# A change to a kernel

A Trainium2 kernel in raw Bass. Each change is traced through the code before it is run; then its result is given, and at the end why.

## The kernel

This version passes the check below. Parts that the changes do not touch are left out, as marked.

~~~python
import concourse.bass as bass
from concourse import mybir
from contextlib import ExitStack
F32 = mybir.dt.float32
BF16 = mybir.dt.bfloat16
U32 = mybir.dt.uint32
ALU = mybir.AluOpType
ACT = mybir.ActivationFunctionType
AX = mybir.AxisListType
BATCH, SEQ, D = 4, 256, 128
CTX_D = 64
HEADS, HD = 16, 8
WIN = 16
P = 128
TILES = BATCH * SEQ // P
TOK = BATCH * SEQ
QT = SEQ // P
E0, F0 = 16, 512
CAP = TOK // E0
PAIRS = E0 // 2
FT = F0 // P
E1, F1 = 8, 192
HT = E1 * F1 // P
# ... lines 24 to 41 left out
HALF = HEADS // 2
# ... lines 43 to 46 left out
LW = P + WIN
# ... lines 48 to 59 left out
    def __init__(self, kind, b, name, qT, kvT, rows, w, cols, vrow, out=None, first=None):
        self.kind, self.b, self.name = kind, b, name
        self.qT, self.kvT, self.rows = qT, kvT, rows
# ... lines 63 to 68 left out
def memory(nc, ctx):
# ... lines 70 to 73 left out
    m.last_loaded = ctx.enter_context(nc.semaphore("last_loaded"))
    m.stage_sems = []
    m.dve_done, m.dve_count = ctx.enter_context(nc.semaphore("dve_done")), [0]
    def sb(name, shape, dt=F32):
        return ctx.enter_context(nc.sbuf_tensor(name, shape, dt))
    m.sb = sb
    m.bank = [ctx.enter_context(nc.psum_tensor(f"bank{i}", [P, 512], F32)) for i in range(8)]
# ... lines 81 to 86 left out
    m.rows = sb("rows", [P, len(ROWS), D])
# ... lines 88 to 91 left out
    m.fcw = sb("fcw", [P, E0 * F0])
# ... lines 93 to 95 left out
    m.arena = sb("arena", [P, 20480])
    a = m.arena
    bf = lambda lo, n: a[:, lo:lo + n].bitcast(BF16)
# ... lines 99 to 103 left out
    m.ident = sb("ident", [P, P])
    m.identb = sb("identb", [P, P], BF16)
# ... lines 106 to 118 left out
    m.hid = sb("hid", [P, 2, 512])
# ... lines 120 to 147 left out
def chain(engine, sem, count=None):
    count = [0] if count is None else count
    def link(ins):
        count[0] += 1
        ins.then_inc(sem, 1)
        engine.wait_ge(sem, count[0])
    return link
class ClassToken:
    def __init__(self, nc, m, dram, ctx):
        self.nc, self.m, self.dram = nc, m, dram
        def sem(n):
            m.stage_sems.append(nc.alloc_semaphore("pre_" + n))
            return m.stage_sems[-1]
        sb = lambda n, s, d=F32: ctx.enter_context(nc.sbuf_tensor("pre_" + n, s, d))
# ... lines 162 to 164 left out
        self.s_k, self.s_ke, self.s_v, self.s_ve, self.s_q, self.s_qe, self.s_sc, self.s_nm, self.s_ex, self.s_pn = [
            sem(n) for n in ("k", "ke", "v", "ve", "q", "qe", "sc", "nm", "ex", "pn")]
# ... lines 167 to 180 left out
    def sync(self, sp, slot):
        m, dram = self.m, self.dram
        if slot == 0:
# ... lines 184 to 189 left out
            sp.dma_start(m.rows[:, :, :].rearrange("p r d -> p (r d)"),
                         dram["rows"].to_broadcast([P, len(ROWS) * D])).then_inc(self.in_rows, 16)
# ... lines 192 to 195 left out
        if slot in S_LOADS:
            i = S_LOADS.index(slot)
            if i == 0:
                sp.wait_ge(self.m1_full, self.m1_no["cls", 1] + 1)
            if i < FC_PARTS:
                part = slice(i * E0 * F0 // FC_PARTS, (i + 1) * E0 * F0 // FC_PARTS)
                sp.dma_start(m.fcw[:, part], dram["fc1T"][:, part]).then_inc(m.fc_loaded, 16)
# ... lines 203 to 208 left out
    def gpsimd(self, pool, slot):
# ... lines 210 to 218 left out
        def select(t, keep, fill, base, cm, pattern):
            step(g.affine_select(out=t, in_=t, compare_op=keep, fill=fill, base=base,
                                 pattern=pattern, channel_multiplier=cm))
# ... lines 222 to 256 left out
    def tensor(self, pe, slot):
        m, t, B = self.m, self.nc.tensor, self.m.bank
# ... lines 259 to 262 left out
        if slot == S_CLS[0]:
            t.matmul(B[3][:, 0:BATCH], w128(m, "cls_q"), m.xT[0][:, 0:TOK:SEQ], start=True, stop=True).then_inc(self.s_q, 1)
# ... lines 265 to 270 left out
        if slot == S_CLS[1]:
# ... lines 272 to 274 left out
            for b in range(BATCH):
                t.matmul(B[3 + b // 2][0:HEADS, (b % 2) * SEQ:(b % 2 + 1) * SEQ], self.qblk[:, b, :],
                         self.kc[:, b * SEQ:(b + 1) * SEQ], start=True, stop=True).then_inc(self.s_sc, 1)
            pe.wait_ge(self.s_ve, 2)
        if slot == S_CLS[2]:
            pe.wait_ge(self.halves, len(H128) + len(H64))
            pe.wait_ge(self.m1_read, self.m1_no["cls", 0])
# ... lines 282 to 285 left out
            ins.then_inc(self.m1_full, 1)
        if slot == S_CLS[3]:
            pe.wait_ge(self.m1_read, self.m1_no["cls", 1])
# ... lines 289 to 292 left out
            ins.then_inc(self.m1_full, 1)
        if slot == S_CLS[4]:
            pe.wait_ge(self.m1_read, self.m1_no["cls", 2])
# ... lines 296 to 298 left out
            ins.then_inc(self.m1_full, 1)
    def scalar(self, act, slot):
        m, s, B = self.m, self.nc.scalar, self.m.bank
        link = chain(act, self.achain, self.act_count)
# ... lines 303 to 312 left out
        if slot == S_CLS[1] + 5:
# ... lines 314 to 317 left out
            s.copy(self.rd[:, :], self.den[:, :]).then_inc(self.s_ex, 1)
    def vector(self, dve, slot):
        m, v, B = self.m, self.nc.vector, self.m.bank
        link = chain(dve, m.dve_done, m.dve_count)
        if slot == 0:
            for side, value in ((0, 0.0), (1, BF16_ONES)):
                v.memset(m.stack_sides[:, :, side, :], value).then_inc(self.rest, 1)
# ... lines 325 to 327 left out
        if slot == S_CLS[0] + 1:
# ... lines 329 to 332 left out
            v.tensor_tensor(self.qblk[:, :, :], self.hmask[:, :].unsqueeze(1).broadcast_to([P, BATCH, HEADS]),
                            self.q4[:, :].unsqueeze(2).broadcast_to([P, BATCH, HEADS]), ALU.mult).then_inc(self.s_qe, 1)
            dve.wait_ge(self.in_rows, 16)
            for c in range(2):
                dve.wait_ge(self.s_v, 4 * c + 4)
                v.tensor_tensor(self.vc[:, 4 * c:4 * c + 4, :], B[2 + 3 * c][:, :].rearrange("p (t e) -> p t e", e=D),
                                row(m, "cls_v").unsqueeze(1).broadcast_to([P, 4, D]), ALU.add).then_inc(self.s_ve, 1)
# ... lines 340 to 348 left out
        if slot == S_CLS[1] + 6:
            dve.wait_ge(self.s_ex, 1)
            link(v.reciprocal(self.negm[:, :], self.rd[:, :]))
            v.tensor_tensor(self.pc[:, :, :], self.pc[:, :, :], self.negm[:, :].unsqueeze(2).broadcast_to([HEADS, BATCH, SEQ]),
                            ALU.mult).then_inc(self.s_pn, 1)
        if slot == S_CLS[2] + 1:
            dve.wait_ge(self.m1_full, self.m1_no["cls", 0] + 1)
            v.tensor_copy(self.pcT[:, :, :], B[7][:, 0:TILES * HEADS].rearrange("p (t h) -> p t h", h=HEADS)).then_inc(self.m1_read, 1)
        if slot == S_CLS[3] + 1:
            dve.wait_ge(self.m1_full, self.m1_no["cls", 1] + 1)
            v.tensor_tensor(self.cx[:, :, :], B[7][:, 0:BATCH * HEADS].rearrange("p (b h) -> p b h", h=HEADS),
                            self.hmask[:, :].unsqueeze(1).broadcast_to([P, BATCH, HEADS]), ALU.mult).then_inc(self.m1_read, 1)
            dve.wait_ge(self.m1_read, self.m1_no["cls", 1] + 1)
            v.tensor_reduce(self.cc[:, :], self.cx[:, :, :], AX.X, ALU.add).then_inc(self.s_cxe, 1)
        if slot == S_CLS[4] + 1:
            dve.wait_ge(self.m1_full, self.m1_no["cls", 2] + 1)
            v.tensor_tensor(m.cls_z[:, :, :], B[7][0:1, :].rearrange("p (b d) -> p b d", d=D),
                            m.x[0][0:1, 0:TILES:QT, :], ALU.add).then_inc(self.m1_read, 1)
            dve.wait_ge(self.m1_read, self.m1_no["cls", 2] + 1)
# ... lines 368 to 387 left out
S_WEIGHTS = 16 + S_X1T + 5
S_COMB = 99
# ... lines 390 to 392 left out
def stack_rest(nc, m, sem):
    for side, value in ((0, 0.0), (1, BF16_ONES)):
        nc.gpsimd.memset(m.stack_sides[:, :, side, :], value).then_inc(sem, 1)
def q_then_k(parts, a, b):
    view = parts[:, :, :, :]
    (row, _), (term, _), (half, _), _ = view.ap
    return bass.AP(view.tensor, view.offset + term * a, [[row, P], [term * (b - a) + half, 2], [1, SEQ]])
def stack_rows(m, n, h, side, rows):
    base = P // 2 * (h // HALF)
    return m.stack[n % 4][base:base + rows, h % HALF, side, :]
def keep_warm(nc, m, bank, times):
    for _ in range(times):
        nc.tensor.matmul(bank[:, :], m.identb[:, :], m.causal_qk[:, 0:4, :], start=True, stop=True)
def clear_values(nc, m, link, sem):
    v = nc.vector
    link(v.memset(m.arena[:, 16384:20480], 0.0))
# ... lines 409 to 414 left out
def attention_pipeline(nc, m, jobs, tag, max_banks, side=None, cleared=False, fill=16):
    ctx = ExitStack()
    side = side(ctx) if side else None
# ... lines 418 to 425 left out
    B = m.bank
# ... lines 427 to 433 left out
    def kept_by(engine, n, heads=HEADS):
        return (sum(e == engine for j in jobs[:n] for _, e in masked[j.kind])
# ... lines 436 to 439 left out
    m1 = sorted([(start[n] + S_OUT, "a_out", n) for n in outs] + [(start[n] + S_SHIFT, "shift", n) for n in range(NJ)]
                + [(start[n] + S_V, "v", n) for n in range(NJ)] + (side.uses if side else []))
    for uses in (m0, m1):
        assert len({slot for slot, _, _ in uses}) == len(uses), "two uses of a shared bank in one slot"
    m0_no = {(s, n): i for i, (_, s, n) in enumerate(m0)}
    m1_no = {(s, n): i for i, (_, s, n) in enumerate(m1)}
    with ctx:
        def sem(n):
            m.stage_sems.append(nc.alloc_semaphore(tag + n))
            return m.stage_sems[-1]
        m0_full, m0_read, m1_full, m1_read = sem("m0_full"), sem("m0_read"), sem("m1_full"), sem("m1_read")
        stack = [sem(f"stack{i}") for i in range(4)]
        shift = [sem(f"shift{i}") for i in range(4)]
        high_in, split, v_in = sem("high_in"), sem("split"), sem("v_in")
        max_mm, max_read, scores, exps, pv_done = sem("max_mm"), sem("max_read"), sem("scores"), sem("exps"), sem("pv_done")
        nm_split, nm_rem, nmT_in = sem("nm_split"), sem("nm_rem"), sem("nmT_in")
        ot_in, y_ready, yT_in, x1_ready, x1T_in = sem("ot_in"), sem("y_ready"), sem("yT_in"), sem("x1_ready"), sem("x1T_in")
        res_ready, var_ready, rstd_ready, veps_ready = sem("res_ready"), sem("var_ready"), sem("rstd_ready"), sem("veps_ready")
# ... lines 458 to 464 stand in the diff
        def early(slot, offset):
            return begin.index(slot - offset) if slot - offset in begin else None
        def inside(slot, offset):
            for n, first in enumerate(start):
                if 0 <= slot - offset - first < 16:
                    return n, slot - offset - first
            return None, 0
        def shift_rows(sp, n):
# ... lines 473 to 476 left out
        def stack_terms(sp, n, step):
            if step == 0:
                if n >= 4:
                    sp.wait_ge(scores, 16 * (n - 3))
                sp.wait_ge(high_in, n + 1)
            else:
                sp.wait_ge(split, TERMS * n + (4 if step == 1 else 6))
# ... lines 484 to 487 left out
        def _(sp):
            for slot in range(slots):
                if side:
                    side.sync(sp, slot)
# ... lines 492 to 494 left out
                for step, (offset, _) in enumerate(S_STACK):
# ... lines 496 to 501 left out
        def _(pool):
            g = nc.gpsimd
            two = [P, 2, SEQ]
            def splitting(n, step):
# ... lines 506 to 508 left out
                if step == 0:
                    pool.wait_ge(high_in, n + 1)
                    g.tensor_tensor(parts[:, 4], src, parts[:, 0], ALU.subtract).then_inc(split, 1)
                if step == 1:
                    g.tensor_copy(parts[:, 3:6:2, 0, :], parts[:, 0, 0:1, :].broadcast_to(two)).then_inc(split, 1)
                    g.tensor_copy(parts[:, 1:3, 1, :], parts[:, 0, 1:2, :].broadcast_to(two)).then_inc(split, 1)
                if step == 2:
                    pool.wait_ge(split, TERMS * n + 1)
                    g.tensor_copy(q_then_k(parts, 1, 3), parts[:, 4]).then_inc(split, 1)
                if step == 3:
                    g.tensor_tensor(rem, src, parts[:, 0], ALU.subtract).then_inc(split, 1)
                if step == 4:
                    pool.wait_ge(split, TERMS * n + 5)
                    g.tensor_tensor(q_then_k(parts, 2, 5), rem, parts[:, 4], ALU.subtract).then_inc(split, 1)
                    pool.wait_ge(split, TERMS * n + 6)
                if step == 5 and j.out:
                    if j.out["wait"] is not None:
                        pool.wait_ge(x1_ready, j.out["wait"])
                    t = slice(QT * j.b, QT * j.b + QT)
                    g.tensor_tensor(m.xres[:, t, :], j.out["x"][:, t, :],
                                    row(m, j.out["bias"]).unsqueeze(1).broadcast_to([P, QT, D]),
                                    ALU.add).then_inc(res_ready, 1)
                    pool.wait_ge(res_ready, out_no[n] + 1)
            windows = [0]
            def keep_window(n, h):
# ... lines 534 to 536 left out
                g.affine_select(out=first, in_=first, compare_op=ALU.is_ge, fill=0.0, base=-1,
                                pattern=[[0, WIN + 1]], channel_multiplier=1).then_inc(window, 1)
                pool.wait_ge(window, 2 * windows[0] + 1)
                g.affine_select(out=part, in_=part, compare_op=ALU.is_ge, fill=0.0, base=WIN,
                                pattern=[[-WIN, QT], [1, LW]], channel_multiplier=-1).then_inc(window, 1)
                pool.wait_ge(window, 2 * windows[0] + 2)
                g.affine_select(out=part, in_=part, compare_op=ALU.is_ge, fill=0.0, base=WIN,
                                pattern=[[WIN, QT], [-1, LW]], channel_multiplier=1).then_inc(kept, 1)
                windows[0] += 1
            def keep_past(n, h):
                pool.wait_ge(exps, 16 * n + h + 1)
                part = m.prob[h % 8].rearrange("p (k c) -> p k c", k=2)[:, :, 0:P]
                g.affine_select(out=part, in_=part, compare_op=ALU.is_ge, fill=0.0, base=0,
                                pattern=[[0, 2], [1, P]], channel_multiplier=-1).then_inc(kept, 1)
            for slot in range(slots):
# ... lines 552 to 563 left out
                if n is not None and jobs[n].out:
                    i = out_no[n]
                    pool.wait_ge(var_ready, i + 1)
                    g.tensor_scalar(m.veps[:, 0:QT], m.mv[:, 0:QT, 1], LN_EPS, None, ALU.add).then_inc(veps_ready, 1)
# ... lines 568 to 572 left out
        def _(pe):
            t = nc.tensor
            for slot in range(slots):
# ... lines 576 to 578 left out
                if n is not None and jobs[n].out:
                    u = m1_no["a_out", n]
                    if u:
                        pe.wait_ge(m1_read, u)
# ... lines 583 to 586 left out
                    ins.then_inc(m1_full, 1)
                n = early(slot, S_QK)
                if n is not None:
# ... lines 590 to 593 left out
                    if j.out_of is not None:
                        pe.wait_ge(x1T_in, j.out_of)
                    sl = slice(j.b * SEQ, (j.b + 1) * SEQ)
                    t.matmul(M0[:, 0:SEQ], j.w[0], j.qT[:, sl], start=True, stop=True)
                    t.matmul(M0[:, SEQ:2 * SEQ], j.w[1], j.kvT[0:j.rows, sl], start=True, stop=True).then_inc(m0_full, 1)
                n = at(slot, S_SHIFT)
                if n is not None:
                    u = m1_no["shift", n]
                    if u:
                        pe.wait_ge(m1_read, u)
# ... lines 604 to 607 left out
                    ins.then_inc(m1_full, 1)
                n = at(slot, S_V)
                if n is not None:
                    j = jobs[n]
                    u = m1_no["v", n]
                    if u:
                        pe.wait_ge(m1_read, u)
                    for k in range(QT):
                        lo = j.b * SEQ + k * P
                        ins = t.matmul(M1[:, k * D:(k + 1) * D], j.kvT[0:j.rows, lo:lo + P], j.w[2], start=True, stop=True)
                    ins.then_inc(m1_full, 1)
# ... lines 619 to 691 left out
                if nh is not None:
# ... lines 693 to 695 left out
                    sins.then_inc(scores, 1)
                for k in range(QT):
                    n, r = inside(slot, S_PV + k)
                    if n is not None and r % 4 == 0:
# ... lines 700 to 716 left out
                        for a, b in zip(cuts, cuts[1:]):
                            for i in range(4):
                                h = 4 * g + i
                                lo = (g // 2) * SEQ
# ... lines 721 to 727 left out
        def _(act):
            s = nc.scalar
            for slot in range(slots):
# ... lines 731 to 733 left out
                if n is not None:
                    j = jobs[n]
                    act.wait_ge(m0_full, m0_no["qk", n] + 1)
                    if n >= 2:
                        act.wait_ge(split, TERMS * (n - 1))
# ... lines 739 to 744 left out
                    s.copy(m.qkl[n % 2][:, 0], m.qk32[n % 2][:, :].rearrange("p (c t) -> p c t", c=2)).then_inc(high_in, 1)
                n = at(slot, S_SHIFT + 1)
                if n is not None:
                    act.wait_ge(m1_full, m1_no["shift", n] + 1)
                    if n >= 2:
                        act.wait_ge(shift[(n - 2) % 4], 32 * ((n - 2) // 4 + 1))
                    s.copy(m.nmT[n % 2][:, :], M1[0:2 * HEADS, 0:P].bitcast(BF16)).then_inc(m1_read, 1)
                    act.wait_ge(m1_read, m1_no["shift", n] + 1)
# ... lines 753 to 784 left out
        def _(dve):
# ... lines 786 to 791 left out
            for slot in range(slots):
# ... lines 793 to 795 left out
                if n is not None:
# ... lines 797 to 800 left out
                    for k in range(QT):
                        for u in range(2):
                            heads = m.vaug[n % 4][:, k].rearrange("p (g u j) c -> p g u j c", g=2, u=2)
                            split = lambda x: x.rearrange("p (g u j d) -> p g u j d", g=2, u=2, d=HD)[:, :, u]
# ... lines 805 to 833 left out
                if n is not None and jobs[n].out:
# ... lines 835 to 838 left out
                    ts = slice(QT * j.b, QT * j.b + QT)
# ... lines 840 to 906 left out
def expert_choice(nc, m, dram):
    with ExitStack() as ctx:
        sem = lambda n: m.ctx.enter_context(nc.semaphore("moe_" + n))
        sb = lambda n, s, d=F32: ctx.enter_context(nc.sbuf_tensor("moe_" + n, s, d))
        B = m.bank
        a = m.arena
        bf = lambda lo, n: a[:, lo:lo + n].bitcast(BF16)
# ... lines 914 to 932 left out
        pick = sb("pick", [P, TILES, E0])
# ... lines 934 to 947 left out
        hid = [m.hid[:, i, :].rearrange("p (a b c) -> p a b c", a=2, c=CAP) for i in range(2)]
# ... lines 949 to 951 left out
        w_in, fc2_in, const, pchain = sem("w_in"), sem("fc2_in"), sem("const"), sem("pchain")
# ... lines 953 to 965 left out
        def _(sp):
# ... lines 967 to 976 left out
        def _(pool):
# ... lines 978 to 1002 left out
            g.affine_select(out=esel[:, :, :, :], in_=esel[:, :, :, :], compare_op=ALU.not_equal, fill=1.0, base=0,
                            pattern=[[-2, PAIRS], [-1, 2], [0, CAP]], channel_multiplier=1).then_inc(const, 1)
            pool.wait_ge(const, 4)
            for c in range(2):
                ts = slice(4 * c, 4 * c + 4)
# ... lines 1008 to 1011 left out
        def _(pe):
# ... lines 1013 to 1101 left out
        def _(act):
# ... lines 1103 to 1124 left out
        def _(dve):
# ... lines 1126 to 1181 left out
            def gate_terms():
# ... lines 1183 to 1185 left out
                v.tensor_tensor(gl[:, :, 2, :], grem[:, :, :], gl[:, :, 1, :], ALU.subtract).then_inc(gl_ready, 1)
# ... lines 1187 to 1199 left out
            def y_terms(c):
# ... lines 1201 to 1205 left out
                v.tensor_tensor(ygl[:, 2, rs], rem, ygl[:, 1, rs], ALU.subtract).then_inc(ygl_ready, 1)
            dve.wait_ge(const, 2)
            dve.wait_ge(w_in, 80)
# ... lines 1209 to 1229 left out
            def norm_half(c):
                ts = slice(4 * c, 4 * c + 4)
# ... lines 1232 to 1238 left out
                v.tensor_scalar(m.veps[:, ts], m.mv[:, ts, 1], LN_EPS, None, ALU.add).then_inc(var_ready, 1)
# ... lines 1240 to 1247 left out
def recurrence(nc, m, dram):
    with ExitStack() as ctx:
        sem = lambda n: m.ctx.enter_context(nc.semaphore("rec_" + n))
        sb = lambda n, s, d=F32: ctx.enter_context(nc.sbuf_tensor("rec_" + n, s, d))
        B = m.bank
# ... lines 1253 to 1256 left out
        hid = [a[:, 14336:16384].rearrange("p (f t) -> p f t", f=FT), a[:, 8192:10240].rearrange("p (f t) -> p f t", f=FT)]
        sq = [m.qk32[i][:, :].rearrange("p (t d) -> p t d", d=D) for i in range(2)]
        sil = [m.hid[:, i, :] for i in range(2)]
# ... lines 1260 to 1264 left out
        ffn_mm, s_in, hid_in, out_mm, var_ready, rstd_ready, zf = [sem(n) for n in (
# ... lines 1266 to 1273 left out
        def _(sp):
            sp.dma_start(m.fcw[:, 0:4608], dram["last"]).then_inc(m.last_loaded, 16)
        @block.gpsimd
        def _(pool):
# ... lines 1278 to 1291 left out
        def _(pe):
# ... lines 1293 to 1310 left out
            def unit(u):
                c, f = divmod(u, FT)
                if u >= 3:
                    pe.wait_ge(hid_in, u - 2)
# ... lines 1315 to 1317 left out
            def product(c):
                pe.wait_ge(hid_in, FT * (c + 1))
# ... lines 1320 to 1355 left out
        def _(act):
# ... lines 1357 to 1360 left out
            def silu(u):
                act.wait_ge(ffn_mm, u + 1)
                if u >= 2:
                    act.wait_ge(hid_in, u - 1)
                s.activation(sil[u % 2], B[3 + 2 * (u % 3)][:, :], ACT.Silu, bias=col(m, f"act{u % FT}")).then_inc(s_in, 1)
# ... lines 1366 to 1379 left out
            s.activation(table[:, :], ndt[:, :], ACT.Silu).then_inc(neg, 1)
# ... lines 1381 to 1388 left out
            for c in range(2):
                act.wait_ge(xt_mm, c + 1)
                s.copy(m.xT[1][:, cols(c)], B[2 + c][:, :]).then_inc(xt_in, 1)
        @block.vector
        def _(dve):
# ... lines 1394 to 1397 left out
            def squares(x, c):
                link(v.tensor_tensor(sq[c], x[:, tiles(c), :], x[:, tiles(c), :], ALU.mult))
                link(v.tensor_reduce(m.veps[:, tiles(c)], sq[c], AX.X, ALU.add))
                v.tensor_scalar(m.veps[:, tiles(c)], m.veps[:, tiles(c)], 1.0 / D, RMS_EPS, ALU.mult, ALU.add).then_inc(ms_ready, 1)
            def scaled(x, c, count):
                dve.wait_ge(rs_ready, count)
                v.tensor_tensor(xn[:, tiles(c), :], x[:, tiles(c), :], m.rstd[:, tiles(c)].unsqueeze(2).broadcast_to([P, 4, D]),
                                ALU.mult).then_inc(xn_ready, 1)
            def scans(c):
                dve.wait_ge(p_in, c + 1)
                link(v.tensor_tensor(fg[:, cols(c)], fg[:, cols(c)], zg[:, cols(c)], ALU.mult))
                for b in range(2 * c, 2 * c + 2):
                    sl = slice(b * SEQ, (b + 1) * SEQ)
                    v.tensor_tensor_scan(h[:, sl], og[:, sl], fg[:, sl], col(m, "h0"), ALU.mult, ALU.add).then_inc(h_ready, 1)
            def gate(c):
                dve.wait_ge(sg_in, c + 1)
                link(v.scalar_tensor_tensor(out=sg[:, cols(c)], in0=B[4 + 3 * c][:, :], scalar=col(m, "yact"), in1=sg[:, cols(c)],
                                            op0=ALU.add, op1=ALU.mult))
            def gated(c):
                dve.wait_ge(y_mm, c + 1)
                v.scalar_tensor_tensor(out=yT[:, cols(c)], in0=B[c][:, :], scalar=col(m, "wy"), in1=sg[:, cols(c)],
                                       op0=ALU.add, op1=ALU.mult).then_inc(y_in, 1)
            def added(c):
                dve.wait_ge(yt_mm, c + 1)
                link(v.tensor_tensor(xr[:, tiles(c), :], by_tile(B[c][:, :]), x3[:, tiles(c), :], ALU.add))
            def residual(c):
                link(v.tensor_tensor(xr[:, tiles(c), :], xr[:, tiles(c), :], x3[:, tiles(c), :], ALU.add))
                link(v.tensor_tensor(xr[:, tiles(c), :], xr[:, tiles(c), :],
                                     row(m, "mlp_out").unsqueeze(1).broadcast_to([P, 4, D]), ALU.add))
            def hidden(u):
                c, f = divmod(u, FT)
                dve.wait_ge(s_in, u + 1)
                v.scalar_tensor_tensor(out=hid[c][:, f, :], in0=B[2 + 2 * (u % 3)][:, :],
                                       scalar=col(m, f"fc{f}"), in1=sil[u % 2], op0=ALU.add, op1=ALU.mult).then_inc(hid_in, 1)
            def norm_half(c):
                dve.wait_ge(out_mm, c + 1)
                link(v.tensor_tensor(xr[:, tiles(c), :], xr[:, tiles(c), :], by_tile(B[c][:, :]), ALU.add))
# ... lines 1435 to 1439 left out
                v.tensor_scalar(m.veps[:, tiles(c)], m.mv[:, tiles(c), 1], LN_EPS, None, ALU.add).then_inc(var_ready, 1)
            def norm_out(c):
                dve.wait_ge(rstd_ready, c + 1)
                for i in range(4 * c, 4 * c + 4):
                    link(v.tensor_scalar(m.x[1][:, i, :], xr[:, i, :], m.mv[:, i, 0:1], m.rstd[:, i:i + 1], ALU.subtract, ALU.mult))
# ... lines 1445 to 1464 left out
                hidden(u)
            norm_half(0)
            norm_out(0)
            norm_half(1)
            norm_out(1)
class Router:
    def __init__(self, nc, m, out, ctx):
        self.nc, self.m, self.out = nc, m, out
# ... lines 1473 to 1483 stand in the diff
        self.idx = sb("idx", [P, TILES, 8], U32)
        self.idxf = sb("idxf", [P, TILES, 2])
        self.iota_i = sb("iota_i", [P, E1], mybir.dt.int32)
        self.iota_e = sb("iota_e", [P, E1])
        self.w = sb("w", [P, TILES, 2])
# ... lines 1489 to 1498 stand in the diff
            ins = self.nc.tensor.matmul(bank[:, i * E1:(i + 1) * E1], self.m.xT[0][:, t * P:(t + 1) * P], self.wr[:, :],
                                        start=True, stop=True)
        return ins
    def largest(self, link, t):
        v = self.nc.vector
        link(v.max(self.top[:, t, :], self.lg[:, t, :]))
        link(v.max_index(self.idx[:, t, :], self.top[:, t, :], self.lg[:, t, :]))
    def gaps(self, link, c):
        v, ts = self.nc.vector, slice(4 * c, 4 * c + 4)
        link(v.tensor_copy(self.idxf[:, ts, :], self.idx[:, ts, 0:2]))
        v.tensor_tensor(self.w[:, ts, :], self.top[:, ts, 0:2], self.top[:, ts, 0:1].broadcast_to([P, 4, 2]),
                        ALU.subtract).then_inc(self.dif, 1)
    def exponentials(self, act, c):
        ts = slice(4 * c, 4 * c + 4)
        act.wait_ge(self.dif, c + 1)
        self.nc.scalar.activation(self.w[:, ts, :], self.w[:, ts, :], ACT.Exp).then_inc(self.ex, 1)
    def weights(self, dve, link, c):
        v, ts = self.nc.vector, slice(4 * c, 4 * c + 4)
        w, den = self.w[:, ts, :], self.den[:, ts]
        dve.wait_ge(self.ex, c + 1)
        link(v.tensor_reduce(den, w, AX.X, ALU.add))
        link(v.reciprocal(den, den))
        link(v.tensor_tensor(w, w, den.unsqueeze(2).broadcast_to([P, 4, 2]), ALU.mult))
    def combination(self, dve, link, c):
        v, ts = self.nc.vector, slice(4 * c, 4 * c + 4)
        dve.wait_ge(self.iot, 2)
        for k, t in enumerate((self.comb, self.comb2)):
# ... lines 1526 to 1550 stand in the diff
            return
# ... lines 1552 to 1564 stand in the diff
            n = S_LOGITS.index(slot)
            pe.wait_ge(self.m1_read, self.m1_no["lg", n])
            pe.wait_ge(self.w_in, 16)
            pe.wait_ge(self.x1T_in, n + 1)
            self.logits(M1, n).then_inc(self.m1_full, 1)
        if slot == S_COMB:
            pe.wait_ge(self.m1_read, self.m1_no["comb", 0])
            self.turn(pe, M1, 0).then_inc(self.m1_full, 1)
    def scalar(self, act, slot):
        if slot == S_WEIGHTS + 1:
            self.exponentials(act, 0)
        if slot == S_COMB + 1:
            act.wait_ge(self.m1_full, self.m1_no["comb", 0] + 1)
            self.turned(self.m.bank[7], 0).then_inc(self.m1_read, 1)
            act.wait_ge(self.m1_read, self.m1_no["comb", 0] + 1)
            self.nc.scalar.sem_inc(self.cT_in, 1)
    def vector(self, dve, slot):
        m, v = self.m, self.nc.vector
        link = chain(dve, m.dve_done, m.dve_count)
        for n, first in enumerate(S_LOGITS):
            if slot == first + 1:
                dve.wait_ge(self.m1_full, self.m1_no["lg", n] + 1)
                v.tensor_copy(self.lg[:, QT * n:QT * n + QT, :], m.bank[7][:, 0:QT * E1].rearrange("p (t e) -> p t e", e=E1)).then_inc(self.m1_read, 1)
                dve.wait_ge(self.m1_read, self.m1_no["lg", n] + 1)
                self.largest(link, QT * n)
            if slot == first + 2:
                self.largest(link, QT * n + 1)
        if slot == S_WEIGHTS:
            self.gaps(link, 0)
        if slot == S_WEIGHTS + 2:
# ... lines 1595 to 1602 stand in the diff
        B = m.bank
        w1, w3 = m.fcw[:, 0:HT * P], m.fcw[:, HT * P:2 * HT * P]
# ... lines 1605 to 1624 stand in the diff
            sp.wait_ge(stored, 32)
        @block.gpsimd
        def _(pool):
            g = nc.gpsimd
            for c in range(2):
                pool.wait_ge(var_ready, c + 1)
                g.tensor_tensor(m.rstd[:, 4 * c:4 * c + 4], m.veps[:, 4 * c:4 * c + 4], m.eps[:, 0:1].broadcast_to([P, 4]),
                                ALU.pow).then_inc(rstd_ready, 1)
                pool.wait_ge(rstd_ready, c + 1)
        @block.tensor
        def _(pe):
            t = nc.tensor
# ... lines 1637 to 1654 stand in the diff
                t.matmul(ACC[c][:, :], w2[:, f, :], hid[u % 2], start=(f == 0), stop=(f == HT - 1)).then_inc(o_mm, 1)
            def untranspose(c):
                pe.wait_ge(oT_in, c + 1)
                for i in range(4):
                    ins = t.transpose(ACC[c][:, i * P:(i + 1) * P], outT[:, 512 * c + i * P:512 * c + (i + 1) * P], m.ident[:, :])
# ... lines 1660 to 1672 stand in the diff
                if u == HT + 3:
                    untranspose(0)
            project(NU - 2)
            project(NU - 1)
            untranspose(1)
        @block.scalar
        def _(act):
            s = nc.scalar
            router.exponentials(act, 1)
            def silu(u):
# ... lines 1683 to 1689 stand in the diff
            for u in range(NU):
                silu(u)
                if u == U_TURN:
                    act.wait_ge(cT_mm, 1)
                    router.turned(B[7], 1).then_inc(router.cT_in, 1)
                if u == HT + 2:
                    out_copy(0)
            out_copy(1)
        @block.vector
        def _(dve):
            v = nc.vector
            link = chain(dve, m.dve_done, m.dve_count)
            last = QT * (BATCH - 1)
            dve.wait_ge(lg_mm, 1)
            link(v.tensor_copy(router.lg[:, last:, :], B[7][:, 0:QT * E1].rearrange("p (t e) -> p t e", e=E1)))
            for i in range(QT):
# ... lines 1706 to 1719 stand in the diff
                link(v.tensor_tensor(x5[:, ts, :], x5[:, ts, :], ACC[c][:, :].rearrange("p (t d) -> p t d", d=D), ALU.add))
                for i in range(4 * c, 4 * c + 4):
                    link(v.bn_stats(m.stats[:, i, :], x5[:, i, :]))
                for i in range(4 * c, 4 * c + 4):
                    ins = v.bn_aggr(m.mv[:, i, :], m.stats[:, i, :])
                link(ins)
                v.tensor_scalar(m.veps[:, ts], m.mv[:, ts, 1], LN_EPS, None, ALU.add).then_inc(var_ready, 1)
            def norm_out(c):
                dve.wait_ge(rstd_ready, c + 1)
                for i in range(4 * c, 4 * c + 4):
                    v.tensor_scalar(m.x[1][:, i, :], x5[:, i, :], m.mv[:, i, 0:1], m.rstd[:, i:i + 1],
# ... lines 1731 to 1742 stand in the diff
                    norm_out(0)
            norm_half(1)
            norm_out(1)
def build(nc, dram, out):
    with ExitStack() as ctx:
        m = memory(nc, ctx)
        layer0_attention(nc, m, dram)
        expert_choice(nc, m, dram)
        recurrence(nc, m, dram)
        last = {"wr": dram["last_r"], "y": out}
        router = Router(nc, m, last, ctx)
        layer1_cross(nc, m, router)
        top2_mixture(nc, m, last, router)
def kernel(**inputs):
# ... lines 1757 to 1782 left out
    rows = {"loc_v": lb[2], "loc_o": a["L0_attn_out_b_loc"], "cls_v": cb[2], "cls_o": a["L0_attn_out_b_cls"],
            "self_v": a["L0_xattn_bv"], "cross_v": a["L0_xattn_bcv"], "self_o": a["L0_xattn_bp"],
            "moe_norm": a["L0_ffn_norm_weight"], "mlp_out": a["L1_attn_b_out"], "enc_v": a["L1_xattn_bv"], "enc_o": a["L1_xattn_bo"]}
    w1 = a["L1_ffn_W1"].transpose(1, 0, 2).reshape(D, E1 * F1)
    w3 = a["L1_ffn_W3"].transpose(1, 0, 2).reshape(D, E1 * F1)
    w2 = a["L1_ffn_W2"].reshape(HT, P, D).transpose(1, 0, 2).reshape(P, HT * D)
    arrays = {
        "x": a["x"],
        "xT": a["x"].reshape(TOK, D).T,
        "ctxT": a["ctx_512"].reshape(TOK, CTX_D).T,
# ... lines 1793 to 1795 left out
        "rows": np.stack([rows[n] for n in ROWS]).reshape(1, len(ROWS) * D),
# ... lines 1797 to 1810 left out
    dram = {k: nc.dram_tensor("in_" + k, v.shape, mybir.dt.from_np(v.dtype), kind="ExternalInput").ap() for k, v in arrays.items()}
# ... lines 1812 to 1815 left out
~~~

## The check

Each version is built for the chip and then run in the instruction-level simulator with its race detector on. The run must end, and the outputs must be finite and agree with the reference within bounds. A version can fail by a data race, a semaphore race, a deadlock, NaN or inf, wrong values, a read of memory that it has not written, or a refusal by the build. The simulator fills memory that was never written with NaN and refuses most reads of bytes that still belong to an earlier tile. The race detector takes semaphore waits and drains, with what follows from them, as order. Queue order serves between TensorE's matmuls and transposes, except in the row-tile case below; on another engine it does not order a compute instruction's write after an earlier compute instruction's read, whatever the distance. It also counts as data races, when nothing orders them, two engines on one PSUM bank and 32-partition quadrant, reads included; two matmuls from different row tiles of one tiling mode into one bank and quadrant; and two Pool instructions in which different Q7 cores both read or both write the same 16 partitions, the cores being counted from each operand's start partition. A wait on an engine's compute instruction covers its earlier compute instructions. Most reads of SBUF or PSUM bytes last written under another tensor's name are refused, padding included.

## Change 1, to the kernel above

~~~diff
--- before.py
+++ after.py
@@ -458,7 +458,7 @@
         ones_in, kept, kept_dve = sem("ones_in"), sem("kept"), sem("kept_dve")
         window = sem("window")
         if side:
-            side.m1_no, side.m1_full, side.m1_read, side.x1T_in = m1_no, m1_full, m1_read, x1T_in
+            side.m1_no, side.m1_full, side.m1_read, side.x1T_in, side.scores = m1_no, m1_full, m1_read, x1T_in, scores
         block = ctx.enter_context(nc.Block())
         def at(slot, offset):
             return start.index(slot - offset) if slot - offset in start else None
@@ -1473,11 +1473,9 @@
         sem = lambda n: m.ctx.enter_context(nc.semaphore("top_" + n))
         sb = lambda n, s, d=F32: ctx.enter_context(nc.sbuf_tensor("top_" + n, s, d))
         self.uses = [(slot, "lg", n) for n, slot in enumerate(S_LOGITS)] + [(S_COMB, "comb", 0)]
-        bf = lambda lo, n: m.fcw[:, lo:lo + n].bitcast(BF16)
-        self.pick_e = bf(3 * HT * P, HT * P // 2).rearrange("p (e h) -> p e h", e=E1)
-        self.pick = bf(3 * HT * P, HT * P // 2)
-        self.pick_words = m.fcw[:, 3 * HT * P:3 * HT * P + HT * P // 2]
-        self.combT = bf(3 * HT * P + HT * P // 2, TOK // 2)
+        self.combT = m.fcw[0:E1, 3 * HT * P:3 * HT * P + TOK]
+        self.rows = nc.dram_tensor("comb_rows", (2, E1, 512), F32).ap()
+        self.weighing = [m.arena[:, 6144 * c:6144 * (c + 1)].rearrange("p (f t) -> p f t", f=HT) for c in range(2)]
         self.wr = sb("wr", [P, E1])
         self.lg = sb("lg", [P, TILES, E1])
         self.top = sb("top", [P, TILES, 8])
@@ -1489,10 +1487,9 @@
         self.den = sb("den", [P, TILES])
         self.comb = sb("comb", [P, TILES, E1])
         self.comb2 = sb("comb2", [P, TILES, E1])
-        self.crem = sb("crem", [P, TILES, E1])
-        self.cpart = sb("cpart", [P, TILES, 3, E1], BF16)
-        self.w_in, self.iot, self.picks, self.ex, self.dif, self.split, self.cT_in = [sem(n) for n in (
-            "w_in", "iot", "picks", "ex", "dif", "split", "cT_in")]
+        self.w_in, self.iot, self.ex, self.dif, self.combined, self.cT_in, self.row_out = [sem(n) for n in (
+            "w_in", "iot", "ex", "dif", "combined", "cT_in", "row_out")]
+        self.spread = [[sem(f"spread{c}_{k}") for k in range(HT // 3)] for c in range(2)]
     def logits(self, bank, n):
         for i in range(QT):
             t = QT * n + i
@@ -1526,25 +1523,29 @@
             link(v.tensor_tensor(t[:, ts, :], self.iota_e[:, :].unsqueeze(1).broadcast_to([P, 4, E1]),
                                  self.idxf[:, ts, k:k + 1].broadcast_to([P, 4, E1]), ALU.is_equal))
             link(v.tensor_tensor(t[:, ts, :], t[:, ts, :], self.w[:, ts, k:k + 1].broadcast_to([P, 4, E1]), ALU.mult))
-        link(v.tensor_tensor(self.comb[:, ts, :], self.comb[:, ts, :], self.comb2[:, ts, :], ALU.add))
-    def terms(self, link, c):
-        v, ts = self.nc.vector, slice(4 * c, 4 * c + 4)
-        link(v.tensor_copy(self.cpart[:, ts, 0, :], self.comb[:, ts, :]))
-        link(v.tensor_tensor(self.crem[:, ts, :], self.comb[:, ts, :], self.cpart[:, ts, 0, :], ALU.subtract))
-        link(v.tensor_copy(self.cpart[:, ts, 1, :], self.crem[:, ts, :]))
-        v.tensor_tensor(self.cpart[:, ts, 2, :], self.crem[:, ts, :], self.cpart[:, ts, 1, :], ALU.subtract).then_inc(self.split, 1)
+        v.tensor_tensor(self.comb[:, ts, :], self.comb[:, ts, :], self.comb2[:, ts, :], ALU.add).then_inc(self.combined, 1)
     def turn(self, pe, bank, c):
-        pe.wait_ge(self.split, c + 1)
+        pe.wait_ge(self.combined, c + 1)
         for i in range(4):
-            ins = self.nc.tensor.transpose(bank[0:3 * E1, i * P // 2:(i + 1) * P // 2].bitcast(BF16),
-                                           self.cpart[:, 4 * c + i].rearrange("p l e -> p (l e)"), self.m.identb[:, :])
+            ins = self.nc.tensor.transpose(bank[0:E1, i * P:(i + 1) * P], self.comb[:, 4 * c + i, :], self.m.ident[:, :])
         return ins
     def turned(self, bank, c):
-        return self.nc.scalar.copy(self.combT[0:3 * E1, 512 * c:512 * c + 512], bank[0:3 * E1, 0:SEQ].bitcast(BF16))
+        return self.nc.scalar.copy(self.combT[:, 512 * c:512 * c + 512], bank[0:E1, :])
+    def spread_out(self, sp, c):
+        sp.wait_ge(self.cT_in, c + 1)
+        sp.dma_start(self.rows[c], self.combT[:, 512 * c:512 * c + 512]).then_inc(self.row_out, 16)
+        sp.wait_ge(self.row_out, 16 * (c + 1))
+        for k in range(HT // 3):
+            for e, f, lo, hi in ((2 * k, 3 * k, 0, P), (2 * k, 3 * k + 1, 0, F1 - P), (2 * k + 1, 3 * k + 1, F1 - P, P),
+                                 (2 * k + 1, 3 * k + 2, 0, P)):
+                sp.dma_start(self.weighing[c][lo:hi, f, :], self.rows[c, e:e + 1, :].to_broadcast([hi - lo, 512])).then_inc(self.spread[c][k], 16)
     def sync(self, sp, slot):
         if slot == 0:
             sp.dma_start(self.wr[:, :], self.out["wr"]).then_inc(self.w_in, 16)
             sp.wait_ge(self.w_in, 16)
+        if slot == S_COMB + 1:
+            sp.wait_ge(self.scores, 16 * (BATCH - 1))
+            self.spread_out(sp, 0)
     def gpsimd(self, pool, slot):
         g = self.nc.gpsimd
         if slot != S_PICK:
@@ -1552,13 +1553,7 @@
         g.iota(self.iota_i[:, :], pattern=[[1, E1]], base=0, channel_multiplier=0).then_inc(self.iot, 1)
         pool.wait_ge(self.iot, 1)
         g.tensor_copy(self.iota_e[:, :], self.iota_i[:, :]).then_inc(self.iot, 1)
-        pool.wait_ge(self.m.last_loaded, 16)
-        g.memset(self.pick_words, 0.0).then_inc(self.picks, 1)
-        for l in range(3):
-            pool.wait_ge(self.picks, 1 + l)
-            g.affine_select(out=self.pick_e, in_=self.pick_e, compare_op=ALU.not_equal, fill=1.0, base=-E1 * l,
-                            pattern=[[-1, E1], [0, F1]], channel_multiplier=1).then_inc(self.picks, 1)
-        pool.wait_ge(self.picks, 4)
+        pool.wait_ge(self.iot, 2)
     def tensor(self, pe, slot):
         M1 = self.m.bank[7]
         if slot in S_LOGITS:
@@ -1595,8 +1590,6 @@
             self.weights(dve, link, 0)
         if slot == S_WEIGHTS + 4:
             self.combination(dve, link, 0)
-        if slot == S_WEIGHTS + 6:
-            self.terms(link, 0)
 def top2_mixture(nc, m, out, router):
     with ExitStack() as ctx:
         sem = lambda n: m.ctx.enter_context(nc.semaphore("top_" + n))
@@ -1605,20 +1598,20 @@
         w2 = m.fcw[:, 2 * HT * P:3 * HT * P].rearrange("p (f d) -> p f d", d=D)
         x5, x5T = m.x[2], m.xT[0]
         a = m.arena
-        hid = [a[:, 512 * i:512 * (i + 1)] for i in range(2)]
-        sil = [a[:, 1024 + 512 * i:1536 + 512 * i] for i in range(2)]
-        outT = a[:, 2048:3072]
-        pick, combT = router.pick, router.combT
+        hid = [a[:, 16384 + 512 * i:16896 + 512 * i] for i in range(2)]
+        sil = [a[:, 17408 + 512 * i:17920 + 512 * i] for i in range(2)]
+        outT = a[:, 18432:19456]
         lg_mm, hg_mm, s_in, gs_in, hid_in = [sem(n) for n in ("lg_mm", "hg_mm", "s_in", "gs_in", "hid_in")]
-        cT_mm, cb_mm, o_mm, oT_in, ot_mm = [sem(n) for n in ("cT_mm", "cb_mm", "o_mm", "oT_in", "ot_mm")]
+        cT_mm, o_mm, oT_in, ot_mm = [sem(n) for n in ("cT_mm", "o_mm", "oT_in", "ot_mm")]
         var_ready, rstd_ready, stored, done = sem("var_ready"), sem("rstd_ready"), sem("stored"), sem("done")
         block = ctx.enter_context(nc.Block())
         NU = 2 * HT
         ACC = (B[6], B[7])
-        U_TURN = 9
+        U_TURN = 5
         @block.sync
         def _(sp):
             y = out["y"].rearrange("b (t p) e -> p (b t) e", p=P)
+            router.spread_out(sp, 1)
             for c in range(2):
                 sp.wait_ge(done, 4 * c + 4)
                 sp.dma_start(y[:, 4 * c:4 * c + 4, :], m.x[1][:, 4 * c:4 * c + 4, :]).then_inc(stored, 16)
@@ -1637,18 +1630,12 @@
             router.logits(B[7], BATCH - 1).then_inc(lg_mm, 1)
             def hidden(u):
                 c, f = divmod(u, HT)
-                k = 3 * (u % 2)
+                k = 2 * (u % 2)
                 if u >= 2:
                     pe.wait_ge(gs_in, u - 1)
                 t.matmul(B[k][:, :], w1[:, f * P:(f + 1) * P], x5T[:, 512 * c:512 * c + 512], start=True, stop=True)
                 t.matmul(B[k + 1][:, :], w3[:, f * P:(f + 1) * P], x5T[:, 512 * c:512 * c + 512],
                          start=True, stop=True).then_inc(hg_mm, 1)
-            def weigh(u):
-                c, f = divmod(u, HT)
-                if u >= 2:
-                    pe.wait_ge(hid_in, u - 1)
-                t.matmul(B[3 * (u % 2) + 2][:, :], pick[0:3 * E1, f * P:(f + 1) * P], combT[0:3 * E1, 512 * c:512 * c + 512],
-                         start=True, stop=True).then_inc(cb_mm, 1)
             def project(u):
                 c, f = divmod(u, HT)
                 pe.wait_ge(hid_in, u + 1)
@@ -1660,13 +1647,10 @@
                 ins.then_inc(ot_mm, 1)
             hidden(0)
             hidden(1)
-            weigh(0)
-            weigh(1)
             for u in range(2, NU):
                 hidden(u)
-                if u == HT:
+                if u == HT + 2:
                     pe.wait_ge(router.cT_in, 2)
-                weigh(u)
                 project(u - 2)
                 if u == U_TURN:
                     router.turn(pe, B[7], 1).then_inc(cT_mm, 1)
@@ -1683,7 +1667,7 @@
                 act.wait_ge(hg_mm, u + 1)
                 if u >= 2:
                     act.wait_ge(hid_in, u - 1)
-                s.activation(sil[u % 2], B[3 * (u % 2)][:, :], ACT.Silu).then_inc(s_in, 1)
+                s.activation(sil[u % 2], B[2 * (u % 2)][:, :], ACT.Silu).then_inc(s_in, 1)
             def out_copy(c):
                 act.wait_ge(o_mm, HT * (c + 1))
                 s.copy(outT[:, 512 * c:512 * c + 512], ACC[c][:, :]).then_inc(oT_in, 1)
@@ -1706,14 +1690,16 @@
                 router.largest(link, last + i)
             router.gaps(link, 1)
             def gated(u):
-                k = 3 * (u % 2)
+                c, f = divmod(u, HT)
+                k = 2 * (u % 2)
                 dve.wait_ge(s_in, u + 1)
                 v.tensor_tensor(sil[u % 2], B[k + 1][:, :], sil[u % 2], ALU.mult).then_inc(gs_in, 1)
                 dve.wait_ge(gs_in, u + 1)
-                dve.wait_ge(cb_mm, u + 1)
+                if f % 3 == 0:
+                    dve.wait_ge(router.spread[c][f // 3], 64)
                 if u >= 2:
                     dve.wait_ge(o_mm, u - 1)
-                v.tensor_tensor(hid[u % 2], B[k + 2][:, :], sil[u % 2], ALU.mult).then_inc(hid_in, 1)
+                v.tensor_tensor(hid[u % 2], router.weighing[c][:, f, :], sil[u % 2], ALU.mult).then_inc(hid_in, 1)
             def norm_half(c):
                 dve.wait_ge(ot_mm, c + 1)
                 ts = slice(4 * c, 4 * c + 4)
@@ -1731,12 +1717,10 @@
                                     ALU.subtract, ALU.mult).then_inc(done, 1)
             for u in range(NU):
                 gated(u)
-                if u == 3:
+                if u == 1:
                     router.weights(dve, link, 1)
-                if u == 4:
+                if u == 2:
                     router.combination(dve, link, 1)
-                if u == 6:
-                    router.terms(link, 1)
                 if u == HT + 4:
                     norm_half(0)
                 if u == HT + 6:
~~~

### Trace

1. Hunks in order.
- Pipeline: `side.scores` is now handed to the side object.
- Router init: `pick`, `pick_words` and the bf16 `combT` go. `combT` becomes fp32 `m.fcw[0:8, 4608:5632]`. New are DRAM `comb_rows` (2, 8, 512) and `weighing[c]` in arena words 6144c to 6144c+6144.
- Tiles and semaphores: `crem`, `cpart`, `picks` and `split` go. `combined`, `row_out` and eight `spread` semaphores arrive.
- `combination` increments `combined`; `terms` goes; `turn` transposes fp32 `comb` into `bank[0:8, 0:512]`; `turned` copies it; `spread_out` is new.
- `sync`: at slot S_COMB + 1 = 100 it waits `scores` >= 48, then calls `spread_out(sp, 0)`.
- `gpsimd`: `wait_ge(self.m.last_loaded, 16)`, the memset and the selects go.
- `vector`: the `terms` slot goes.
- `top2_mixture`: `hid`, `sil` and `outT` move to arena 16384..19456; `cb_mm` and `weigh` go; U_TURN is 5; the `cT_in` wait moves to u = 14; banks become 0/1 and 2/3; `gated` reads `weighing`.

2. Geometry of the spread. HT = 12, so `weighing[c]` is 12*512 = 6144 words, which fits. For k = 0: expert 0 fills f=0 rows 0:128 and f=1 rows 0:64; expert 1 fills f=1 rows 64:128 and f=2 rows 0:128. That is 128 + 64 = 192 = F1 hidden units each. For k = 3, experts 6 and 7 fill f = 9..11. Every byte of the three f slots is written. Four DMAs of 16 give 64, and `dve.wait_ge(router.spread[c][f // 3], 64)` asks for the full total, so no partial count can satisfy it.

3. DRAM round trip. The store of `rows[c]` increments `row_out` by 16, then `sp.wait_ge(self.row_out, 16 * (c + 1))` precedes the reads. The second store is issued only after the first count was complete, so the two do not share a count in flight. The Trainium skill's DMA page asks for exactly this completion wait; it is present.

4. Does `combT` reach SP complete? At slot 100 ACT copies with `m1_read`, waits for it, then does `sem_inc(cT_in)`, and SP waits `cT_in` >= 1. For c = 1 the copy itself carries the increment, and SP waits 2. The columns 0:512 and 512:1024 are disjoint, and partitions 0:8 match source and target.

5. Is arena 0:6144 free at slot 100? The pipeline reuses `m.stack[n % 4]` for job n after `scores >= 16 * (n - 3)`, so 48 frees the stacks of jobs 0, 1 and 2. A stack of 8 heads, 2 sides and 256 bf16 columns is 2048 words, so three make 6144. Their placement at word 0 is in lines left out; the number 48 fits that placement. `weighing[1]` is written only in the next block, when the attention has ended. Can the SP wait hang? PE's scores for job 2 must not depend on SP work after slot 100. S_WEIGHTS = 16 + S_X1T + 5 places job 1's end well after its scores, and slot 99 is later still, which makes a cycle implausible; the exact offsets are left out.

6. PE order in `top2_mixture`, by hand. `hidden(0)`, `hidden(1)` use banks 0/1 and 2/3. u=2: `hidden(2)` waits `gs_in` >= 1, and `gated(0)` has by then read bank 1, itself after `s_in` for bank 0. Then `project(0)`. u=5: `hidden(5)`, `project(3)`, then `turn` waits `combined` >= 2. DVE issues `weights` after `gated(1)` and `combination` after `gated(2)`; `gated(2)` needs `o_mm` >= 1 from `project(0)` at u=2. No cycle there.

7. Bank 7. The logits of batch 3 go there, and DVE reads them before `combination`, so `combined` >= 2 covers that read. ACT copies the turned rows after `silu(5)`, which needs `hid_in` >= 4 and so `gated(3)`, which needs only `spread[0][1]`. ACC[1] is bank 7, first written by `project(12)` at u=14, exactly behind `pe.wait_ge(router.cT_in, 2)`. At u=12 and 13 only `project(10)` and `project(11)` run, into bank 6. The last trip, u=23, projects 21 with `hid_in` >= 22. Closed.

8. DVE's later trips. `gated(12)` waits `spread[1][0]`, which SP fills after `cT_in` 2, reached around u=5. Both inputs of the product are SBUF from partition 0, the output is SBUF, and `o_mm` >= u-1 protects `hid[u % 2]`. Legal operands. `combination` still waits `iot` 2, and Pool reaches that.

9. Waits that left with the removed block. The `picks` chain served only `pick`, now unused. `last_loaded` is different: `sp.dma_start(m.fcw[:, 0:4608], dram["last"]).then_inc(m.last_loaded, 16)` writes the words that `w1`, `w3` and `w2` name, since 3*HT*P = 4608. Pool's old wait preceded a memset at 4608 and up, disjoint from that DMA, so its useful effect was to carry the load's completion through Pool to the end of the attention block.

10. Is there another wait on it? The recurrence's SP body is that one DMA with no wait. In `top2_mixture` PE begins with `router.logits(...)` and then `hidden(0)`: `t.matmul(B[k][:, :], w1[:, f * P:(f + 1) * P], ...)`. `hidden(0)` has no wait at all, and `hidden(2)` waits only `gs_in`. `project` waits `hid_in` and `o_mm` follows. SP in the new block waits `cT_in` and `row_out`. None concerns the load. Could `row_out` or `w_in`, later DMAs of the same queue, cover it? The skill's DMA page says completion is not FIFO per issuing engine, so a later DMA's semaphore says nothing of the earlier one. A block's end orders what engines executed; SP only issued this DMA. The body of `layer1_cross`, and Pool's part of the recurrence, are left out, so a second wait there cannot be excluded; no printed line has one.

11. Consequence. The transfer was issued a whole stage earlier, so the bytes have very likely landed and values would be right, yet DMA write and matmul read of `fcw[:, 0:4608]` have no edge between them.

12. Semaphore total: ten new names, three gone, net plus seven; the overall count cannot be formed. SBUF shrinks.

13. Weighing. The spread, banks and turn close. The riskiest new arena write rests on `scores` >= 48. What remains open is the lost `last_loaded` wait, leaving the first `w1` matmul unordered against its load. The forecast is a data race on `fcw`, with the reserve that an unseen wait may exist.

Verdict before the run: it fails with a data race (chance of passing: 27 in 100).

### Result

The version passed the check. It also gave the right result on a Trainium2 chip.

## Why change 1 passed

A near version failed with a semaphore race:

~~~text
SemaphoreRace: SP (I-7490) increments semaphore 137:top_spread2 from 64 to 80 and is not ordered after DVE (I-7796)'s wait for it >= 64, which can be met by SP (I-6036) (incremented it to 16), SP (I-6037) (incremented it to 32), SP (I-6038) (incremented it to 48), SP (I-6039) (incremented it to 64) and also by SP (I-6037) (incremented it to 32), SP (I-6038) (incremented it to 48), SP (I-6039) (incremented it to 64) and this update: on hardware the wait may pass after either.
~~~

From that version to this one:

~~~diff
--- before.py
+++ after.py
@@ -1490,5 +1490,5 @@
         self.w_in, self.iot, self.ex, self.dif, self.combined, self.cT_in, self.row_out = [sem(n) for n in (
             "w_in", "iot", "ex", "dif", "combined", "cT_in", "row_out")]
-        self.spread = [sem(f"spread{k}") for k in range(HT // 3)]
+        self.spread = [[sem(f"spread{c}_{k}") for k in range(HT // 3)] for c in range(2)]
     def logits(self, bank, n):
         for i in range(QT):
@@ -1539,5 +1539,5 @@
             for e, f, lo, hi in ((2 * k, 3 * k, 0, P), (2 * k, 3 * k + 1, 0, F1 - P), (2 * k + 1, 3 * k + 1, F1 - P, P),
                                  (2 * k + 1, 3 * k + 2, 0, P)):
-                sp.dma_start(self.weighing[c][lo:hi, f, :], self.rows[c, e:e + 1, :].to_broadcast([hi - lo, 512])).then_inc(self.spread[k], 16)
+                sp.dma_start(self.weighing[c][lo:hi, f, :], self.rows[c, e:e + 1, :].to_broadcast([hi - lo, 512])).then_inc(self.spread[c][k], 16)
     def sync(self, sp, slot):
         if slot == 0:
@@ -1697,5 +1697,5 @@
                 dve.wait_ge(gs_in, u + 1)
                 if f % 3 == 0:
-                    dve.wait_ge(router.spread[f // 3], 64 * (c + 1))
+                    dve.wait_ge(router.spread[c][f // 3], 64)
                 if u >= 2:
                     dve.wait_ge(o_mm, u - 1)
~~~

The likeliest break is the completion count of the spread DMAs. Each group of three `f` slots is filled by four DMAs of 16, and DVE waits for 64 before `gated` reads `weighing[c]`.

SP starts the second half's spread after `cT_in` reaches 2. That follows `combination` for the second half, which DVE issues after `gated(2)`, so nothing holds the half-1 increments back until `gated(6)` has passed its wait for group 2 of half 0.

The near version had one semaphore per group for both halves. Its message names `top_spread2`: I-6036 to I-6039 bring it to 64, and I-7490 can bring it to 80 unordered with I-7796's wait for >= 64. Three half-0 increments plus I-7490 can meet that wait, so the remaining half-0 transfer, I-6036, may not have landed.

Here `self.spread = [[sem(f"spread{c}_{k}") ...` gives each half its own semaphore, and `dve.wait_ge(router.spread[c][f // 3], 64)` can be met only by all four DMAs of that half and group. The rule is in the message, and the Trainium skill's DMA page gives the same hazard for two DMAs in flight that share one semaphore. The store and reload of `comb_rows` is ordered by `sp.wait_ge(self.row_out, 16 * (c + 1))`.

The trace in hindsight. Step 10 went wrong. It turned the removed `pool.wait_ge(self.m.last_loaded, 16)` into a race on `fcw`, holding that a later DMA on SP's queue could not cover the load. It stretched the DMA page's case of a later DMA on fewer engines into a rule for every later DMA, and took that for the detector's rule; steps 11 and 13 rest on it. `sp.wait_ge(self.w_in, 16)` follows a DMA that SP issues after the load. That is likely the covering order; the run does not name it. Each engine's increment lands after that engine's earlier writes, and the page's counterexample is a later DMA that uses one engine. Both SBUF tiles here have 128 partitions, so the later DMA likely uses all 16 engines and covers the load on each, though the source shapes are not printed and the page still advises waiting on the load's own semaphore. The right chip result shows only that the bytes had landed in that run. Step 10 also stated what a block's end orders without support.

Step 2 counted 64 correctly but never asked whether the two halves could share a count. Step 7's "needs only `spread[0][1]`" is incomplete: `hid_in` >= 4 also needs `gated(0)`, hence `spread[0][0]`.

To carry over. Where DMAs of two halves can be in flight together and a consumer waits for one half's total, check that each half and group has its own semaphore. When a load's explicit wait is removed, judge the detector's order and the chip's completion rule separately.
